# A change to a kernel

A Trainium2 kernel in raw Bass. Each change is traced through the code before it is run; then its result is given, and at the end why.

## The inputs

From the reference program:

~~~python
kernel_name = 'mk_flamingo_gated_d2_seqx_r8_46d71f'
~~~

The reference program's inputs, by name, type and shape:

~~~text
x: float32 [8, 100, 256]
ctx_512: float32 [8, 1444, 64]
g_xattn: float32 [2]
g_ffn: float32 [2]
L0_xattn_Wq: float32 [256, 256]
L0_xattn_Wkv_expand: float32 [512, 64]
L0_xattn_Wout: float32 [256, 256]
L0_ffn_router_w: float32 [8, 256]
L0_ffn_gate_up_proj: float32 [8, 256, 1024]
L0_ffn_down_proj: float32 [8, 512, 256]
L0_ffn_shared_gate_w: float32 [256, 512]
L0_ffn_shared_up_w: float32 [256, 512]
L0_ffn_shared_down_w: float32 [512, 256]
L1_xattn_Wq: float32 [2048, 256]
L1_xattn_w_kc_q: float32 [16, 128, 192]
L1_xattn_w_kc_kv: float32 [16, 128, 64]
L1_xattn_W_qr: float32 [16, 192, 64]
L1_xattn_W_kr: float32 [16, 64, 64]
L1_xattn_Wo: float32 [256, 2048]
L1_ffn_ln1_w: float32 [256]
L1_ffn_ln2_w: float32 [256]
L1_ffn_Wq: float32 [256, 4096]
L1_ffn_Wk: float32 [256, 512]
L1_ffn_Wv: float32 [256, 512]
L1_ffn_Wo: float32 [4096, 256]
L1_ffn_Wr: float32 [256, 32]
L1_ffn_expert_bias: float32 [32]
L1_ffn_Wg: float32 [32, 256, 128]
L1_ffn_Wu: float32 [32, 256, 128]
L1_ffn_Wd: float32 [32, 128, 256]
L1_ffn_Wsg: float32 [256, 128]
L1_ffn_Wsu: float32 [256, 128]
L1_ffn_Wsd: float32 [128, 256]
~~~

## The kernel

This version passes the check below. Parts that the changes do not touch are left out, as marked.

~~~python
import concourse.bass as bass
from concourse import mybir
from contextlib import ExitStack
fp32 = mybir.dt.float32
fp32r = mybir.dt.float32r
bf16 = mybir.dt.bfloat16
u32 = mybir.dt.uint32
ALU = mybir.AluOpType
ACT = mybir.ActivationFunctionType
AX = mybir.AxisListType
def flamingo(nc, a, out, scratch, sorted_x, sorted_y):
    P = 128
    B, S, D = a["ctx_T"].shape[0], a["rope_q"].shape[2], a["xT"].shape[0]
    T = B * S
    NC = D // P
    HALF = T // 2
    HB = B // 2
    SK, DC = a["ctx_T"].shape[2], a["ctx_T"].shape[1] // 2
# ... lines 19 to 27 left out
    H1 = a["L1_xattn_w_kc_qT"].shape[1]
    QB = a["L1_xattn_w_kc_qT"].shape[2]
    QH = QB // 2
# ... lines 31 to 33 left out
    HQ = H1 * S
# ... lines 35 to 46 left out
    with ctx:
# ... lines 48 to 52 left out
        hT = sb("hT", [P, NC, T])
# ... lines 54 to 76 left out
        zerof = sb("zerof", [P, D])
# ... lines 78 to 80 left out
        PS = ctx.enter_context(nc.psum_tensor("PS", [P, 8, 512], fp32))
        st = ExitStack()
        wq0T = sb("wq0T", [P, NC, D], stack=st)
        wo0T = sb("wo0T", [P, NC, D], stack=st)
        wkv0T = sb("wkv0T", [DC, 2 * D], stack=st)
        c0T = sb("c0T", [DC, T], stack=st)
        q0T = sb("q0T", [P, NC, T], stack=st)
        k0T = sb("k0T", [P, NC, T], stack=st)
        v0 = sb("v0", [S, B, D], stack=st)
# ... lines 90 to 92 left out
        att0 = dict(D=sb("d0", [S, 3, HPC, S], stack=st), P=sb("p0", [S, 2, HPC, S], stack=st),
                    T=sb("pt0", [S, 2, HPC, S], stack=st), mx=sb("mx0", [S, 2, HPC], stack=st),
# ... lines 95 to 129 left out
        htok = sb("htok", [S, B, D], stack=st)
        xs = sb("xs", [P, 4, D], stack=st)
# ... lines 132 to 135 left out
        yt = sb("yt", [P, 4, D], stack=st)
        back = sb("back", [S, B, D], stack=st)
# ... lines 138 to 141 left out
        wsd = sb("wsd", [P, SL0, D], stack=st)
        wdn = sb("wdn", [P, E0, SL0, D], stack=st)
# ... lines 144 to 146 left out
        HI = 4
        w2p = sb("w2p", [P, H1 // 2, D], stack=st)
        qs = sb("qs", [P, B, H1, S], fp32r, stack=st)
# ... lines 150 to 153 left out
        kcosN = sb("kcosN", [KP, KT, DC], stack=st)
        ksinN = sb("ksinN", [KP, KT, DC], stack=st)
        kvn = sb("kvn", [KP, 2, KT, DC], stack=st)
        kvs = rstd[0:KP, 0:KT * DC].rearrange("p (t d) -> p t d", d=DC)
        st2 = ExitStack()
        wqhT = sb("wqhT", [P, 2, HI, NC, P], stack=st2)
        kcq = sb("kcq", [P, 2, HI, QB], stack=st2)
        wqrT = sb("wqrT", [DC, 2, HI, 2, QH], stack=st2)
        wkrT = sb("wkrT", [DC, 2, HI, 2, DC], stack=st2)
        wohT = sb("wohT", [P, 2, HI, D], stack=st2)
        kckv = sb("kckv", [P, 2, HI, DC], stack=st2)
        wp = sb("wp", [QH, H1, 2, P], stack=st2)
        ropeq = sb("ropeq", [QH, 4, S], stack=st2)
        qhk = sb("qhk", [P, 2, HALF], stack=st2)
        qlo = sb("qlo", [P, 2, HALF], fp32r, stack=st2)
        rp = sb("rp", [QH, 2, 4, HALF], stack=st2)
        rr = sb("rr", [QH, 2, 2, HALF], stack=st2)
# ... lines 171 to 173 left out
        kl2 = sb("kl2", [DC + 2, 2, SK], fp32r, stack=st3)
        qm2 = sb("qm2", [DC + 2, 2, HQ], fp32r, stack=st3)
        prob = sb("prob", [KP, RING, 2, GC], stack=st3)
        ones = sb("ones", [KP, DC], stack=st3)
        keep = sb("keep", [DC + 2, 1], stack=st3)
# ... lines 179 to 182 left out
        accp = [t.rearrange("p (g n) -> p g n", g=2) for t in (xc[0:KP, 0], hT[0:KP, 1])]
        accd = xc[0:KP, 1].rearrange("p (g n) -> p g n", g=2)
        craw, crec, csum = sq[:, 0, 0:GC], sq[:, 0, GC:2 * GC], sq[:, 1, 0:GC]
        cx = hT[:, 0].rearrange("p (j s) -> p j s", s=S)
# ... lines 187 to 197 left out
        wo2 = sb("wo2", [P, HG, D], stack=st2)
        wqh = sb("wqh", [P, NC, HG * P], fp32r, stack=st2)
        wql = sb("wql", [P, NC, HG * P], fp32r, stack=st2)
        woh = sb("woh", [P, HG, D], fp32r, stack=st2)
        wol = sb("wol", [P, HG, D], fp32r, stack=st2)
# ... lines 203 to 254 left out
        xa = {k: sem(f"xa_{k}") for k in ("rope", "f", "fe", "fd", "qh", "qhe", "qb", "rp", "rr", "qp",
# ... lines 256 to 261 left out
        XQ = 2 * H1
        fs.update(hs=xa["qh"], wqh=xa["qhi"], wql=xa["qlo"], woh=xa["qhe"], wol=xa["qst"], ol=xa["qb"])
# ... lines 264 to 270 left out
        NA = H1 // HI
# ... lines 272 to 288 left out
        def unit_columns(m):
            return slice(m * P, m * P + P) if m < MT - 1 else slice(HQ - P, HQ)
# ... lines 291 to 302 left out
        def half(h):
            return slice(h * HALF, (h + 1) * HALF)
        def toks(b):
            return slice(b * S, (b + 1) * S)
        @block.sync
        def _(sp):
# ... lines 309 to 325 left out
            sp.dma_start(sorted_x.rearrange("(n p) d -> p n d", p=P), zerof[:, None, :].to_broadcast([P, NT, D])).then_inc(ms0["zero"], 16)
# ... lines 327 to 342 left out
                if halves:
                    sp.dma_start(m["wf"][:, slot, 4, :], down[:, 0, :]).then_inc(ld, 16)
                    sp.dma_start(m["wf"][:, slot, 5, :], down[:, 1, :]).then_inc(ld, 16)
                else:
                    sp.dma_start(m["wf"][:, slot, 4:6, :], down).then_inc(ld, 16)
            m1 = moe1
            for w, src in ((wsg, "L0_ffn_shared_gate_w"), (wsu, "L0_ffn_shared_up_w"), (wsd, "L0_ffn_shared_down_w")):
                sp.dma_start(w[:], a[src].rearrange("(c p) n -> p c n", p=P)).then_inc(ms0["wsh"], 16)
            for e in range(E0):
                sp.dma_start(wdn[:, e], dn0[e]).then_inc(ms0["wdn"], 16)
            end_stage(sp, ST_N1)
            def load_tile(i):
                sp.dma_start(xs[:, i % 4, :], sorted_x[i * P:(i + 1) * P, :]).then_inc(ms0["ld"][i % 4], 16)
            def store_tile(i):
                sp.wait_ge(ms0["ye"], i + 1)
                sp.dma_start(sorted_y[i * P:(i + 1) * P, :], yt[:, i % 4, :]).then_inc(ms0["st"][i % 4], 16)
            sp.wait_ge(ms0["sc"], 16 * B)
            for i in range(4):
                load_tile(i)
            for i in range(NT):
                if i + 4 < NT:
                    sp.wait_ge(ms0["xt"], i + 1)
                    load_tile(i + 4)
                store_tile(i)
            end_stage(sp, ST_MOE0)
            for n in range(4):
                sp.dma_start(ropeq[:, n, :], a["rope_q"][n]).then_inc(xa["rope"], 16)
            def load_folds(t):
                hs, j, ld = slice(t * HI, (t + 1) * HI), t % 2, xl["ldf"][t % 2]
                sp.dma_start(wqrT[:, j].rearrange("r h c q -> r h (c q)"), a["L1_xattn_W_qrT"][:, hs, :]).then_inc(ld, 16)
                sp.dma_start(wkrT[:, j].rearrange("r h c q -> r h (c q)"), a["L1_xattn_W_krT"][:, hs, :]).then_inc(ld, 16)
                sp.dma_start(wohT[:, j], a["L1_xattn_WoT"][:, hs, :]).then_inc(ld, 16)
                sp.dma_start(kckv[:, j], a["L1_xattn_w_kc_kvT"][:, hs, :]).then_inc(ld, 16)
            def load_queries(t):
                hs, j, ld = slice(t * HI, (t + 1) * HI), t % 2, xl["ldq"][t % 2]
                sp.dma_start(wqhT[:, j].rearrange("p h c k -> p h (c k)"), a["L1_xattn_WqT"][:, hs, :]).then_inc(ld, 16)
                sp.dma_start(kcq[:, j], a["L1_xattn_w_kc_qT"][:, hs, :]).then_inc(ld, 16)
            for t in range(2):
                load_folds(t)
                load_queries(t)
            end_stage(sp, ST_N2)
            def load_turned(b):
                sp.dma_start(krt[:], a["ctx_T"][b]).then_inc(xb["ldt"], 16)
                sp.dma_start(ksw1[:], a["ctx_Tswap"][b]).then_inc(xb["ldt"], 16)
# ... lines 387 to 400 stand in the diff
            for b in range(-1, B):
                if b + 2 < B:
                    sp.wait_ge(xb["kl"], 3 * (b + 2))
                    load_turned(b + 2)
                if 0 <= b < B - 1:
                    sp.wait_ge(xb["nrot"], 3 * (b + 1))
                    if b > 0:
                        sp.wait_ge(xb["pv"], 4 * b)
                    load_values(b + 1)
                if b + 1 < B:
                    sp.wait_ge(xb["free"], slots_before_rows(b + 1))
                    for r, src in ((DC, nmh), (DC + 1, nml)):
                        row = qm2.bitcast(fp32)[r:r + 1, (b + 1) % 2, :]
                        body, tail = src.bitcast(fp32)[0:MT - 1, :], src.bitcast(fp32)[MT - 1:MT, MT * P - HQ:P]
                        sp.dma_start(row[:, 0:(MT - 1) * P].rearrange("o (m n) -> o m n", n=P), body).then_inc(xb["qm"], 16)
                        sp.dma_start(row[:, (MT - 1) * P:HQ], tail).then_inc(xb["qm"], 16)
            end_stage(sp, ST_XB)
            sp.dma_start(wk2[:], a["L1_ffn_Wk"].rearrange("(c p) n -> p c n", p=P)).then_inc(fs["ldk"], 16)
            sp.dma_start(wv2[:], a["L1_ffn_Wv"].rearrange("(c p) n -> p c n", p=P)).then_inc(fs["ldk"], 16)
            for n in range(2):
                sp.dma_start(rope2[:, n, :], a["rope_f"][n]).then_inc(fs["ldk"], 16)
            wq2_d = a["L1_ffn_Wq"].rearrange("(c p) n -> p c n", p=P)
            wo2_d = a["L1_ffn_Wo"].rearrange("(g h p) n -> g p h n", p=P, h=HG)
            def load_wq2(t):
                sp.dma_start(wq2[:], wq2_d[:, :, t * (HG * P):(t + 1) * (HG * P)]).then_inc(fs["ldq"], 16)
            def load_wo2(t):
                sp.dma_start(wo2[:], wo2_d[t]).then_inc(fs["ldo"], 16)
            load_wq2(0)
            load_wo2(0)
            for t in range(ST_N3, ST_F):
                end_stage(sp, t)
            for t in range(1, G2):
                sp.wait_ge(fs["wql"], XQ + t * HG)
                load_wq2(t)
                sp.wait_ge(fs["wol"], XQ + t * HG)
                load_wo2(t)
            end_stage(sp, ST_F)
            wg1 = a["L1_ffn_Wg"].rearrange("e (c p) n -> e p c n", p=P)
            wu1 = a["L1_ffn_Wu"].rearrange("e (c p) n -> e p c n", p=P)
            wd1 = a["L1_ffn_Wd"].rearrange("e p (m n) -> e p m n", n=P)
            def load_routing(v, j):
                sp.dma_start(m1["wb"][:, j, :], scratch[bass.ds(v + E0, 1), :].to_broadcast([P, T])).then_inc(ms1["ld"][j], 16)
            def load1(it, first):
                for j in range(4):
# ... lines 445 to 461 left out
            for n in range(2 * NC):
                sp.wait_ge(done, n + 1)
                sp.dma_start(out_d[n // 2][:, half(n % 2)], xT[:, n // 2, half(n % 2)]).then_inc(stored, 16)
# ... lines 465 to 467 left out
        def _(pool):
            pool.memset(ident[:], 0.0).then_inc(made, 1)
            pool.memset(mean_w[:], 1.0 / D).then_inc(made, 1)
# ... lines 471 to 501 left out
            def normalise(m, n0, u):
# ... lines 503 to 505 left out
                pool.tensor_tensor(m["P"][:, u % 2], m["D"][:, u % 3],
# ... lines 507 to 552 left out
            def rotate_turned(b, n):
                g, k = n // 3, n % 3
                cols = slice(SEG[g][0], SEG[g][0] + SEG[g][1])
# ... lines 556 to 560 left out
                elif k == 1:
# ... lines 562 to 565 left out
            def rotate_values(b, k):
# ... lines 567 to 571 left out
                elif k == 1:
# ... lines 573 to 576 left out
            for u in range(2 * H1):
# ... lines 578 to 584 left out
                elif u in (25, 27, 29):
# ... lines 586 to 591 left out
            pool.affine_select(out=keep[:], in_=keep[:], compare_op=ALU.is_ge, fill=0.0, base=DC - 1,
# ... lines 593 to 632 left out
            def low_query_weights(m):
                v = slice(m % HG * P, (m % HG + 1) * P)
# ... lines 635 to 666 left out
        def _(act):
# ... lines 668 to 680 left out
            def norm(t, src):
                n = 2 * SQUARES.index(t)
                act.activation(warm[:, n:n + 1] if n < 8 else warm[:, 1:2], epsc[:, 0:1], ACT.Sqrt)
                for h in range(2):
# ... lines 685 to 689 left out
                    act.activation(sq[:, :, half(h)], inp[:, :, half(h)], ACT.Square).then_inc(ns["sq"], 1)
# ... lines 691 to 693 left out
            for c in range(NC):
                for h in range(2):
                    act.wait_ge(p0["q"], c * 2 + h + 1)
                    act.activation(q0T[:, c, half(h)], PS[:, c * 2 + h, 0:HALF], ACT.Copy).then_inc(p0["qe"], 1)
            for b in range(0, B, 2):
                act.wait_ge(p0["v"], b // 2 + 1)
                act.activation(v0[:, b:b + 2, :], PS[0:S, b // 2, :].rearrange("p (b n) -> p b n", b=2),
                               ACT.Copy)
            end_stage(act, ST_PROJ0)
            def exps(m, n0, u, scale):
                act.wait_ge(at["sub"], n0 + u + 1)
                act.activation(m["D"][:, u % 3], m["D"][:, u % 3], ACT.Exp, scale=scale).then_inc(at["exp"], 1)
            def keep_transposed(m, n0, u):
# ... lines 707 to 709 left out
                act.activation(m["T"][:, u % 2].rearrange("p (k h) s -> p k (h s)", k=2), PS[0:S, 4:6, 0:4 * S],
                               ACT.Copy).then_inc(at["pte"], 1)
            def keep0(u):
                act.wait_ge(at["pv"], u + 1)
                act.activation(o0T[:, u % NC, toks(u // NC)], PS[:, 6 + u % 2, 0:S], ACT.Copy).then_inc(at["pve"], 1)
# ... lines 715 to 728 left out
            for b in range(B):
                act.wait_ge(ro0["tt"], b // 2 + 1)
                act.activation(htok[:, b, :], PS[0:S, 4 + b // 2, (b % 2) * D:(b % 2 + 1) * D], ACT.Copy,
# ... lines 732 to 737 left out
            def keep_tokens(i):
# ... lines 739 to 741 left out
                act.activation(xsT[:, i % 2].rearrange("p c n -> p (c n)"), PS[:, 4 * (i % 2) + 3, 0:D], ACT.Copy).then_inc(ms0["xe"], 1)
# ... lines 743 to 746 left out
                act.activation(sgt[:, i % 2], PS[:, 4 * (i % 2), 0:I0], ACT.Silu).then_inc(ms0["sg"], 1)
            def keep_hidden(i):
                act.wait_ge(ms0["at"], i + 1)
                if i >= 2:
                    act.wait_ge(ms0["y"], i - 1)
                act.activation(actT[:, i % 2].rearrange("p j n -> p (j n)"), PS[:, 4 * (i % 2) + 2, 0:I0], ACT.Copy).then_inc(ms0["ae"], 1)
            for k in range(SL0):
                shared_gate(k, (1, 3)[k % 2])
            keep_tokens(0)
            for i in range(NT):
                tile_gate(i)
                if i >= 1:
                    keep_hidden(i - 1)
                if i + 1 < NT:
                    keep_tokens(i + 1)
            shared_gate(SL0, 0)
            keep_hidden(NT - 1)
            for k in range(1, SL0):
                shared_gate(SL0 + k, 4 * (k % 2))
            end_stage(act, ST_MOE0)
            norm("n2", None)
            end_stage(act, ST_N2)
            def high_weights(m, ms, v, slot, turn, first, each):
                act.wait_ge(ms["ld"][slot], turn * each)
                if not first:
                    act.wait_ge(ms["d"], 2 * v - 6)
                act.activation(m["wh"][:, slot], m["wf"][:, slot], ACT.Copy).then_inc(ms["whi"], 1)
            def gate(m, ms, n, k, first):
                act.wait_ge(ms["gu"], n + 1)
                if not first:
                    act.wait_ge(ms["act"], n - 1)
                act.activation(m["sg"][:, k % 2], PS[:, 2 * (k % 2), 0:HALF], ACT.Silu).then_inc(ms["sg"], 1)
            def high_act(m, ms, n, k, first, ready="aw"):
                act.wait_ge(ms[ready], n + 1)
                if not first:
                    act.wait_ge(ms["d"], n - 3)
                act.activation(m["ah"][:, k % 4], m["act"][:, k % 4], ACT.Copy).then_inc(ms["ah"], 1)
            def slices(m, ms, va, count, first, each, turn0, begin=0, final=False):
                for j in range(begin, count):
                    v = va + j
                    for q in range(2):
                        k = 2 * j + q
                        n = 2 * va + k
                        gate(m, ms, n, k, first and k < 2)
                        if not (first and k == 0):
# ... lines 792 to 806 stand in the diff
                    dst = qs[:, (u % 2) * HB:(u % 2) * HB + HB, u // 2, :]
                    act.activation(dst[0:DC], PS[0:DC, 6 + u % 2, 0:HALF].rearrange("p (b s) -> p b s", s=S), ACT.Copy).then_inc(xa["qhi"], 1)
                    if u >= 2:
                        act.wait_ge(xa["qst"], u - 1)
                    act.activation(qlo[DC:P, u % 2], PS[DC:P, 6 + u % 2, 0:HALF], ACT.Copy).then_inc(xa["qlo"], 1)
            end_stage(act, ST_XA)
            def high_keys(b, g):
                cols = slice(SEG[g][0], SEG[g][0] + SEG[g][1])
                act.wait_ge(xb["rot"], 9 * b + 3 * g + 3)
                if b >= 2:
                    act.wait_ge(xb["s"], SP_ * (b - 1))
                act.activation(kth[:, b % 2, cols], krt[:, cols], ACT.Copy).then_inc(xb["kth"], 1)
            def high_queries(b):
                if b >= 2:
                    act.wait_ge(xb["s"], SP_ * (b - 1))
                if b == 0:
                    act.wait_ge(xb["z"], 3)
                act.activation(qm2[:, b % 2], qs[0:DC + 2, b].rearrange("p h s -> p (h s)"), ACT.Copy,
                               scale=keep[:, 0:1]).then_inc(xb["q2"], 1)
            def probabilities(b, s):
                n, k = b * SP_ + s, key_rows(s % KT)
                act.wait_ge(xb["s"], n + 1)
                if n >= RING:
                    m = n - RING
                    i, t = m // KT, m % KT
                    act.wait_ge(xb["pv"], m // 6 + 1)
                    if ADDS[t] is None:
                        act.wait_ge(xb["ad"], 3 * i + (2 if t == KT - 1 else 1))
                    else:
                        act.wait_ge(xb["ap"], 8 * i + ADDS[t])
                act.activation(prob[0:k, n % RING], PS[0:k, 2 * (n % 2):2 * (n % 2) + 2, 0:GC], ACT.Exp).then_inc(xb["ex"], 1)
            def keep_context(i):
                act.wait_ge(xb["pv"], 2 * i + 2)
                if i >= 1:
                    act.wait_ge(xb["cx"], i)
                act.activation(craw, PS[:, 7, 0:GC], ACT.Copy).then_inc(xb["raw"], 1)
            def keep_sums(i, k):
                act.wait_ge(xb["fill"], k + 1)
                if i >= 1:
                    act.wait_ge(xb["inv"], 4 * i)
                act.activation(csum, PS[:, 4 + k % 3, 0:GC], ACT.Copy).then_inc(xb["sums"], 1)
            high_keys(0, 0)
            high_queries(0)
            high_keys(0, 1)
# ... lines 851 to 874 left out
            for n in range(2 * G2):
# ... lines 876 to 878 left out
                for lo, hi in ((slice(0, H), slice(H, P)), (slice(H, P), slice(0, H))):
                    act.activation(ksw[lo, n % 4], PS[hi, n, 0:HALF], ACT.Copy).then_inc(fs["kw"], 1)
            for b in range(B):
                act.wait_ge(fs["v"], b + 1)
                act.activation(v2[:, b, :], PS[0:S, b, :], ACT.Copy).then_inc(fs["ve"], 1)
            def swap_queries(n):
# ... lines 885 to 888 left out
                act.activation(qsw[0:H, n % 2], PS[H:P, bank, 0:HALF], ACT.Copy).then_inc(fs["qw"], 1)
                act.activation(qsw[H:P, n % 2], PS[0:H, bank, 0:HALF], ACT.Copy).then_inc(fs["qw"], 1)
# ... lines 891 to 893 left out
            def keep_turned2(v):
# ... lines 895 to 897 left out
                act.activation(pt2[:, v % 2], PS[0:S, 2, 0:4 * S], ACT.Copy).then_inc(at["pte"], 1)
            def keep_values2(v):
# ... lines 900 to 906 left out
                act.activation(o2h[:, y % 3, :, b % HB, :], PS[:, 3, 0:4 * S].rearrange("p (h s) -> p h s", s=S),
                               ACT.Copy).then_inc(at["pve"], 1)
            def high_query_weights(m):
                g, n = m // HG, m % HG
                v = slice(n * P, (n + 1) * P)
# ... lines 912 to 914 left out
                act.activation(wqh[:, :, v], wq2[:, :, v], ACT.Copy).then_inc(fs["wqh"], 1)
            def high_output_weights(m):
# ... lines 917 to 920 left out
                act.activation(woh[:, h], wo2[:, h], ACT.Copy).then_inc(fs["woh"], 1)
# ... lines 922 to 941 left out
            act.activation(moe1["hh"][:], h1[:], ACT.Copy).then_inc(ms1["hh"], 1)
            act.wait_ge(ms1["ld"][0], 48)
            act.activation(moe1["wh"][:, 0], moe1["wf"][:, 0], ACT.Copy).then_inc(ms1["whi"], 1)
            act.wait_ge(ro2["lg"], 1)
            act.activation(sc2[:], PS[0:S, 0, 0:B * E1].rearrange("p (b e) -> p b e", e=E1), ACT.Sigmoid).then_inc(ro2["sig"], 1)
            for h in range(2):
                act.wait_ge(ro2["t"], h + 1)
                act.activation(rT2[:, half(h)], PS[0:E1, 2 + h, 0:HALF], ACT.Copy).then_inc(ro2["te"], 1)
# ... lines 950 to 961 left out
        def _(dve):
            def centre(t, src):
                for h in range(2):
                    dve.wait_ge(ns["mean"], 2 * ROOTS.index(t) + h + 1)
                    dve.tensor_tensor(xc[:, :, half(h)], src[:, :, half(h)],
# ... lines 967 to 972 left out
            def scale(t, src, dst, w=None):
                r, bank = 2 * ROOTS.index(t), 6 if t == "r0" else 4
                for h in range(2):
                    dve.wait_ge(ns["bc"], r + h + 1)
                    if w is None:
                        last = dve.tensor_tensor(dst[:, :, half(h)], src[:, :, half(h)],
# ... lines 979 to 981 left out
                    else:
                        if t == "r0":
                            dve.wait_ge(ns["ms"], 3 + h)
                        for c in range(NC):
                            dve.scalar_tensor_tensor(dst[:, c, half(h)], src[:, c, half(h)], ln_w[:, w, c:c + 1],
# ... lines 987 to 993 left out
            norm("n0", xT, hT)
            end_stage(dve, ST_N0)
            for c in range(NC):
                for h in range(2):
                    dve.wait_ge(p0["k"], c * 2 + h + 1)
                    dve.tensor_copy(k0T[:, c, half(h)], PS[:, 4 + c * 2 + h, 0:HALF])
            end_stage(dve, ST_PROJ0)
            def shift(m, n0, u):
# ... lines 1002 to 1007 left out
                dve.tensor_tensor(m["D"][:, u % 3].rearrange("p (k h) s -> p k h s", k=2), banks,
                                  m["mx"][:, u % 2].rearrange("p (k h) -> p k h", k=2)[:, :, :, None].to_broadcast([S, 2, 4, S]),
                                  ALU.subtract).then_inc(at["sub"], 1)
            def inverse_sum(m, n0, u):
                dve.wait_ge(at["exp"], n0 + u + 1)
                dve.tensor_reduce(m["mx"][:, u % 2], m["D"][:, u % 3], AX.X, ALU.add).then_inc(at["sum"], 1)
# ... lines 1014 to 1023 left out
            def residual(done, base, gcol):
                for c in range(NC):
                    for h in range(2):
                        if done is not None:
                            dve.wait_ge(done, c * 2 + h + 1)
                        dve.scalar_tensor_tensor(xT[:, c, half(h)], PS[:, base + 2 * c + h, 0:HALF], gates[:, gcol:gcol + 1],
                                                 xT[:, c, half(h)], ALU.mult, ALU.add)
# ... lines 1031 to 1033 left out
            norm("n1", xT, hT)
# ... lines 1035 to 1085 left out
            def keep_output(i):
# ... lines 1087 to 1089 left out
                dve.tensor_copy(yt[:, i % 4, :], PS[:, 4 * (i % 2) + 3, D:2 * D]).then_inc(ms0["ye"], 1)
            def moe_residual(h, bank, ready, count):
                dve.wait_ge(ready, count)
                for c in range(NC):
                    dve.scalar_tensor_tensor(xT[:, c, half(h)], PS[:, bank + c, 0:HALF], gates[:, 2:3], xT[:, c, half(h)],
                                             ALU.mult, ALU.add).then_inc(ms0["res"], 1)
            for k in range(SL0):
                shared_product(k, (2, 7)[k % 2])
            moe_residual(0, 4, ms0["sd"], SL0)
            for i in range(NT):
                tile_product(i)
                if i >= 2:
                    keep_output(i - 2)
            shared_product(SL0, 1)
            keep_output(NT - 2)
            shared_product(SL0 + 1, 5)
            keep_output(NT - 1)
            for k in range(2, SL0):
                shared_product(SL0 + k, 4 * (k % 2) + 1)
            moe_residual(0, 6, ms0["cb"], 1)
            moe_residual(1, 2, ms0["cb"], 2)
            end_stage(dve, ST_MOE0)
            norm("n2", xT, hT)
            end_stage(dve, ST_N2)
            def product(m, ms, n, k, first, slot=None, q=None):
                dve.wait_ge(ms["sg"], n + 1)
                if not first:
                    dve.wait_ge(ms["d"], n - 3)
                if slot is None:
                    dve.tensor_tensor(m["act"][:, k % 4], m["sg"][:, k % 2], PS[:, 2 * (k % 2) + 1, 0:HALF], ALU.mult).then_inc(ms["act"], 1)
                else:
                    dve.tensor_tensor(m["aw"][:, k % 2], m["sg"][:, k % 2], PS[:, 2 * (k % 2) + 1, 0:HALF], ALU.mult).then_inc(ms["act"], 1)
                    dve.wait_ge(ms["act"], n + 1)
                    dve.tensor_tensor(m["act"][:, k % 4], m["aw"][:, k % 2], m["wb"][:, slot, half(q)], ALU.mult).then_inc(ms["aw"], 1)
            def low_act(m, ms, n, k):
                dve.wait_ge(ms["ah"], n + 1)
                dve.tensor_tensor(m["al"][:, k % 4], m["act"][:, k % 4], m["ah"][:, k % 4].bitcast(fp32),
                                  ALU.subtract).then_inc(ms["al"], 1)
            def slices(m, ms, va, count, first, weighted, begin=0):
                for j in range(begin, count):
                    for q in range(2):
                        k = 2 * j + q
                        n = 2 * va + k
                        product(m, ms, n, k, first and k < 4, j % 4 if weighted else None, q)
# ... lines 1134 to 1143 stand in the diff
                    dve.wait_ge(xa["qb"], u + 1)
                    if u >= 2:
                        dve.wait_ge(xa["rr"], 2 * u - 2)
                    bl = 2 + 2 * (u % 2)
                    lo = PS[0:QH, bl, 0:HALF].rearrange("p (b s) -> p b s", s=S)
                    hi = PS[0:QH, bl + 1, 0:HALF].rearrange("p (b s) -> p b s", s=S)
                    o = [rp[:, u % 2, n].rearrange("p (b s) -> p b s", s=S) for n in range(4)]
                    dve.tensor_tensor(o[0], lo, cosl, ALU.mult).then_inc(xa["rp"], 1)
                    dve.tensor_tensor(o[1], hi, sinl, ALU.mult).then_inc(xa["rp"], 1)
                    dve.tensor_tensor(o[2], hi, cosh, ALU.mult).then_inc(xa["rp"], 1)
                    dve.tensor_tensor(o[3], lo, sinh, ALU.mult).then_inc(xa["rp"], 1)
                w = u - 2
                if w >= 0:
                    dve.wait_ge(xa["qlo"], w + 1)
                    dst = qs[:, (w % 2) * HB:(w % 2) * HB + HB, w // 2, :]
                    dve.tensor_tensor(dst[DC:P], PS[DC:P, 6 + w % 2, 0:HALF].rearrange("p (b s) -> p b s", s=S),
                                      qlo[DC:P, w % 2].bitcast(fp32).rearrange("p (b s) -> p b s", s=S),
                                      ALU.subtract).then_inc(xa["qst"], 1)
            end_stage(dve, ST_XA)
            slot, freed = iter(range(1 << 20)), iter(range(1, 1 << 20))
            def low_keys(b, g):
                cols = slice(SEG[g][0], SEG[g][0] + SEG[g][1])
                dve.wait_ge(xb["kth"], 3 * b + g + 1)
                dve.tensor_tensor(kl2[0:DC, b % 2, cols], krt[0:DC, cols], kth[0:DC, b % 2, cols].bitcast(fp32),
                                  ALU.subtract).then_inc(xb["kl"], 1)
            def maximum(u):
                k, g, m = next(slot), u // MT, u % MT
                dve.wait_ge(xb["fill"], k + 1)
                dve.tensor_reduce(mx3[:, m, g:g + 1], PS[:, 4 + k % 3, 0:SEG[g][1]], AX.X, ALU.max).then_inc(xb["free"], 1)
                return next(freed)
            def negative_maxima(b, k):
                dve.wait_ge(xb["free"], k)
                dve.tensor_reduce(nmx[:], mx3[:], AX.X, ALU.max, negate=True).then_inc(xb["nmx"], 1)
            def maxima_rows(b):
                k = next(slot)
                dve.wait_ge(xb["fill"], k + 1)
                if b >= 1:
                    dve.wait_ge(xb["qm"], 64 * b)
                dve.tensor_copy(nmh[:], PS[0:MT, 4 + k % 3, 0:P]).then_inc(xb["nmh"], 1)
                dve.wait_ge(xb["nmh"], b + 1)
                dve.tensor_tensor(nml[:], PS[0:MT, 4 + k % 3, 0:P], nmh[:].bitcast(fp32), ALU.subtract).then_inc(xb["free"], 1)
                next(freed)
            def add_probabilities(i, s):
                if s == 8:
                    n = i * KT + 7
                    dve.wait_ge(xb["ex"], n + 1)
                    dve.tensor_tensor(accd, prob[:, (n - 4) % RING], prob[:, n % RING], ALU.add).then_inc(xb["ad"], 1)
                elif s == 0:
# ... lines 1192 to 1215 left out
            dve.memset(kl2[DC:DC + 2].bitcast(fp32), 1.0).then_inc(xb["one"], 1)
# ... lines 1217 to 1266 left out
            def split_inputs(h):
                dve.tensor_copy(h1h[:, :, half(h)], h1[:, :, half(h)]).then_inc(fs["hs"], 1)
                dve.wait_ge(fs["hs"], XQ + 2 * h + 1)
                dve.tensor_tensor(h1l[:, :, half(h)], h1[:, :, half(h)], h1h[:, :, half(h)].bitcast(fp32),
                                  ALU.subtract).then_inc(fs["hs"], 1)
            split_inputs(0)
            for n in range(2 * G2):
                k_ = kr[:, n // 2, half(n % 2)].rearrange("p (b s) -> p b s", s=S)
# ... lines 1275 to 1303 left out
            def add_outputs(x, c):
                dve.wait_ge(fs["o"], 3 * x + c + 2)
                r = R[:, c, half(x % 2)]
# ... lines 1307 to 1360 left out
            for c in range(NC):
                for h in range(2):
                    n = 2 * c + h
                    dve.scalar_tensor_tensor(xT[:, c, half(h)], PS[:, 4 + n, 0:HALF], gates[:, 3:4], xT[:, c, half(h)],
# ... lines 1365 to 1367 left out
        def _(pe):
# ... lines 1369 to 1380 left out
            def norm(t, src):
                n = 2 * SQUARES.index(t)
                if src is not None:
                    for h in range(2):
                        for c in range(NC):
                            last = mm(PS[:, h, 0:HALF], mean_w[:], src[:, c, half(h)], start=(c == 0), stop=(c == NC - 1))
# ... lines 1387 to 1398 left out
            for c in range(NC):
                for h in range(2):
                    for i in range(NC):
                        last = mm(PS[:, c * 2 + h, 0:HALF], wq0T[:, i, c * P:(c + 1) * P], hT[:, i, half(h)],
                                  start=(i == 0), stop=(i == NC - 1))
                    last.then_inc(p0["q"], 1)
            for c in range(NC):
                for h in range(2):
                    mm(PS[:, 4 + c * 2 + h, 0:HALF], wkv0T[:, c * P:(c + 1) * P], c0T[:, half(h)],
                       start=True, stop=True).then_inc(p0["k"], 1)
            for b in range(0, B, 2):
                pe.wait_ge(p0["qe"], b // 2 + 1)
                for i in range(2):
                    last = mm(PS[0:S, b // 2, i * D:(i + 1) * D], c0T[:, toks(b + i)], wkv0T[:, D:2 * D], start=True, stop=True)
# ... lines 1413 to 1449 left out
            for c in range(NC):
                for h in range(2):
                    for i in range(NC):
                        last = mm(PS[:, c * 2 + h, 0:HALF], wo0T[:, i, c * P:(c + 1) * P], o0T[:, i, half(h)],
# ... lines 1454 to 1468 left out
            for b in range(B):
                for c in range(NC):
                    last = mm(PS[0:S, 0, b * E0:(b + 1) * E0], hT[:, c, toks(b)], rwT[:, c, :], start=(c == 0), stop=(c == NC - 1))
            last.then_inc(ro0["lg"], 1)
            for b in range(B):
                for c in range(NC):
                    last = pe.transpose(PS[0:S, 4 + b // 2, (b % 2) * D + c * P:(b % 2) * D + (c + 1) * P], hT[:, c, toks(b)], ident[:])
# ... lines 1476 to 1487 left out
            def shared_hidden(n, h, bg, bu):
                k = n % SL0
                for w, bank in ((wsg, bg), (wsu, bu)):
                    for c in range(NC):
                        last = mm(PS[:, bank, 0:HALF], w[:, c, k * P:(k + 1) * P], hT[:, c, half(h)], start=(c == 0), stop=(c == NC - 1))
# ... lines 1493 to 1522 left out
            def tile_down(i, e):
# ... lines 1524 to 1526 left out
                for j in range(SL0):
                    rhs = wdn[:, bass.ds(e, 1), j, :].rearrange("p o n -> p (o n)")
                    last = mm(PS[:, 4 * (i % 2) + 3, D:2 * D], actT[:, i % 2, j, :], rhs, start=(j == 0), stop=(j == SL0 - 1))
# ... lines 1530 to 1569 left out
            tile_down(NT - 1, tile_expert[NT - 1])
            pe.wait_ge(ms0["ae"], NT)
            pe.wait_ge(ms0["ye"], NT - 1)
            for k in range(SL0):
                shared_down(SL0 + k, 2, stop=False)
                if k + 2 < SL0:
                    shared_hidden(SL0 + k + 2, 1, *((0, 1), (4, 5))[k % 2])
            pe.wait_ge(ms0["ye"], NT)
            combine(0, 6, True)
            combine(1, 2, False)
            end_stage(pe, ST_MOE0)
            norm("n2", xT)
            end_stage(pe, ST_N2)
            def split3(out_, wh, wl, mh, ml, start, stop):
                mm(out_, wh, mh, start=start, stop=False)
                mm(out_, wh, ml, start=False, stop=False)
                return mm(out_, wl, mh, start=False, stop=stop)
            def hidden(m, ms, n, k, j, v, q, first):
                if q == 0:
                    pe.wait_ge(ms["wlo"], v + 1)
                if not first:
                    pe.wait_ge(ms["act"], n - 1)
                for t in range(2):
                    for c in range(NC):
                        last = split3(PS[:, 2 * (k % 2) + t, 0:HALF], m["wh"][:, j % 4, 2 * t + c], m["wl"][:, j % 4, 2 * t + c],
                                      m["hh"][:, c, half(q)], m["hl"][:, c, half(q)], c == 0, c == NC - 1)
                last.then_inc(ms["gu"], 1)
            def down(m, ms, n, k, j, q, stop=False):
                pe.wait_ge(ms["al"], n + 1)
                for c in range(NC):
                    last = split3(PS[:, 4 + 2 * c + q, 0:HALF], m["wh"][:, j % 4, 4 + c], m["wl"][:, j % 4, 4 + c],
                                  m["ah"][:, k % 4], m["al"][:, k % 4], False, stop)
                last.then_inc(ms["d"], 1)
            def slices(m, ms, va, count, first, final=False):
                for j in range(count):
                    for q in range(2):
                        k = 2 * j + q
                        n = 2 * va + k
                        hidden(m, ms, n, k, j, va + j, q, first and k < 2)
                        if not (first and k < 2):
                            down(m, ms, n - 2, k - 2, (j - 1) % 4, q)
                if final:
                    for q in range(2):
                        down(m, ms, 2 * (va + count - 1) + q, 2 * (count - 1) + q, count - 1, q, stop=True)
# ... lines 1614 to 1650 stand in the diff
                                  start=True, stop=True)
                    last.then_inc(xa["qb"], 1)
# ... lines 1653 to 1664 stand in the diff
                k = len(held)
                if k >= 3:
                    pe.wait_ge(*held[k - 3])
                held.append(emptied_by)
                return 4 + k % 3
            freed = iter(range(1, 1 << 20))
            def queries_keys(b, u):
                g, m = u // MT, u % MT
                cols, keys = unit_columns(m), slice(SEG[g][0], SEG[g][0] + SEG[g][1])
                if m == 0:
                    pe.wait_ge(xb["kth"], 3 * b + g + 1)
                    pe.wait_ge(xb["kl"], 3 * b + g + 1)
                if u == 0:
                    pe.wait_ge(xb["one"], 1)
                    pe.wait_ge(xb["q2"], b + 1)
                bank = PS[:, next_slot((xb["free"], next(freed))), 0:SEG[g][1]]
                mm(bank, qs[:, b].rearrange("p h s -> p (h s)")[:, cols], kth[:, b % 2, keys], start=True, stop=False)
                mm(bank, qm2[:, b % 2, cols], kl2[:, b % 2, keys], start=False, stop=True).then_inc(xb["fill"], 1)
            def maxima_turned(b):
                k = next_slot((xb["free"], next(freed)))
                pe.wait_ge(xb["nmx"], b + 1)
                pe.transpose(PS[0:MT, k, 0:P], nmx[:], ident[:]).then_inc(xb["fill"], 1)
            def scores(b, s):
                n, hp, t = b * SP_ + s, s // KT, s % KT
                keys = slice(t * KP, t * KP + key_rows(t))
                if s == 0:
                    pe.wait_ge(xb["qm"], 64 * (b + 1))
                if n >= 2:
                    pe.wait_ge(xb["ex"], n - 1)
                for g in range(2):
                    mm(PS[0:key_rows(t), 2 * (n % 2) + g, 0:GC], kth[:, b % 2, keys],
                       qs[:, b, 8 * hp + 4 * g:8 * hp + 4 * g + 4].rearrange("p h s -> p (h s)"), start=True, stop=False)
                for g in range(2):
                    last = mm(PS[0:key_rows(t), 2 * (n % 2) + g, 0:GC], kl2[:, b % 2, keys],
                              qm2[:, b % 2, (2 * hp + g) * GC:(2 * hp + g + 1) * GC], start=False, stop=True)
                last.then_inc(xb["s"], 1)
            def values(c):
                b, i = c // 4, c // 2
                if c % 4 == 0:
                    pe.wait_ge(xb["nrot"], 3 * (b + 1))
                if c % 2 == 0 and i >= 1:
                    pe.wait_ge(xb["raw"], i)
                pe.wait_ge(xb["ex"], 6 * c + 6)
                for n in range(6 * c, 6 * c + 6):
                    t = n % KT
                    for g in range(2):
                        last = mm(PS[g * DC:g * DC + DC, 7, 0:GC], kvn[0:key_rows(t), b % 2, t], prob[0:key_rows(t), n % RING, g],
                                  start=(t == 0), stop=(t == KT - 1))
                last.then_inc(xb["pv"], 1)
            def probability_sums(i):
                k = next_slot((xb["sums"], i + 1))
                pe.wait_ge(xb["ad"], 3 * i + 3)
                for g in range(2):
                    last = mm(PS[g * DC:g * DC + DC, k, 0:GC], ones[:], accd[:, g], start=True, stop=True)
                last.then_inc(xb["fill"], 1)
            def project(b):
                k = next_slot((xb["free"], next(freed)))
                pe.wait_ge(xb["cx"], 2 * b + 2)
                for c in range(NC):
                    for p in range(H1 // 2):
                        last = mm(PS[:, k, c * S:(c + 1) * S], w2p[:, p, c * P:(c + 1) * P], cx[:, p], start=(p == 0), stop=(p == H1 // 2 - 1))
# ... lines 1726 to 1752 left out
            for n in range(2 * G2):
                g, q = n // 2, n % 2
                for c in range(NC):
                    last = mm(PS[:, n, 0:HALF], wk2[:, c, g * P:(g + 1) * P], h1[:, c, half(q)], start=(c == 0), stop=(c == NC - 1))
# ... lines 1757 to 1762 left out
            def queries2(n):
# ... lines 1764 to 1773 left out
                v = slice(m * P, (m + 1) * P)
                for c in range(NC):
                    mm(PS[:, query_bank(n), 0:HALF], wqh[:, c, v], h1h[:, c, half(h)], start=(c == 0), stop=False)
                    mm(PS[:, query_bank(n), 0:HALF], wqh[:, c, v], h1l[:, c, half(h)], start=False, stop=False)
                    last_ = mm(PS[:, query_bank(n), 0:HALF], wql[:, c, v], h1h[:, c, half(h)], start=False, stop=(c == NC - 1))
# ... lines 1779 to 1808 left out
            def outputs2(x, j):
# ... lines 1810 to 1819 left out
                for i in range(2):
                    h = 4 * k + j % 2 * 2 + i
                    y, v = (2 * x + k) % 3, slice(c * P, (c + 1) * P)
# ... lines 1823 to 1854 left out
def kernel(**inputs):
# ... lines 1856 to 1862 left out
    B, S, D = inputs["x"].shape
    SK, DC = inputs["ctx_512"].shape[1:]
    KT = 12
    KP = -(-SK // KT)
    QB = inputs["L1_xattn_w_kc_q"].shape[2]
    H1, P = inputs["L1_xattn_w_kc_q"].shape[0:2]
    arg = {k: np.asarray(v) for k, v in inputs.items()}
    ctx = arg.pop("ctx_512")
    def swap(t):
        return np.concatenate([t[..., DC // 2:], t[..., :DC // 2]], axis=-1)
    def turned(t):
        return np.concatenate([np.swapaxes(t, -1, -2)] * 2, axis=-2)
    def tiled(t):
        pad = np.zeros(t.shape[:-2] + (KT * KP - SK, DC), np.float32)
        t = np.concatenate([t, pad], axis=-2)
        return np.swapaxes(t.reshape(t.shape[:-2] + (KT, KP, DC)), -3, -2)
    laid = {
        "ctx_T": turned(ctx), "ctx_Tswap": turned(swap(ctx)), "ctx_N": tiled(ctx), "ctx_Nswap": tiled(swap(ctx)),
        "xT": arg.pop("x").reshape(B * S, D).T,
        "ctx0T": ctx[:, :S].reshape(B * S, DC).T,
# ... lines 1883 to 1886 left out
        "L1_xattn_WqT": arg.pop("L1_xattn_Wq").reshape(H1, P, D // P, P).transpose(3, 0, 2, 1).reshape(P, H1, D),
# ... lines 1888 to 1891 left out
        "L1_xattn_WoT": arg.pop("L1_xattn_Wo").T.reshape(H1, P, D).transpose(1, 0, 2),
# ... lines 1893 to 1895 left out
    sk_, ck_ = (np.repeat(t, 2, axis=-1) for t in rope(SK, DC))
    sk_ = sk_ * np.where(np.arange(DC) < DC // 2, -1, 1).astype(np.float32)
# ... lines 1898 to 1908 left out
    out = nc.dram_tensor("out_0", (D, B * S), fp32, kind="ExternalOutput").ap()
    scratch = nc.dram_tensor("routing", (64, B * S), fp32, kind="Internal").ap()
    rows = (B * S // P + inputs["L0_ffn_gate_up_proj"].shape[0]) * P
    sorted_x, sorted_y = (nc.dram_tensor(n, (rows, D), fp32, kind="Internal").ap() for n in ("sorted_x", "sorted_y"))
    flamingo(nc, aps, out, scratch, sorted_x, sorted_y)
    r = run_bass_kernel_spmd(nc, [arrays], core_ids=[0])
    return r.results[0]["out_0"].T.reshape(B, S, D)
~~~

## The check

Each version is built for the chip and then run in the instruction-level simulator with its race detector on. The run must end, and the outputs must be finite and agree with the reference within bounds. A version can fail by a data race, a semaphore race, a deadlock, NaN or inf, wrong values, a read of memory that it has not written, or a refusal by the build. The simulator fills memory that was never written with NaN and refuses most reads of bytes that still belong to an earlier tile.

## Change 1, to the kernel above

~~~diff
--- before.py
+++ after.py
@@ -387,14 +387,13 @@
             def load_values(b):
                 sp.dma_start(kvn[:, b % 2], a["ctx_N"][b]).then_inc(xb["ldn"], 16)
                 sp.dma_start(kvs, a["ctx_Nswap"][b]).then_inc(xb["ldn"], 16)
-            for t in range(2, NA):
-                sp.wait_ge(xa["f"], (t - 1) * HI)
-                load_folds(t)
             for tab, src in ((kcosT, "rope_kcosT"), (ksinT, "rope_ksinT"), (kcosN, "rope_kcosN"), (ksinN, "rope_ksinN")):
                 sp.dma_start(tab[:], a[src]).then_inc(xb["tab"], 16)
             load_turned(0)
             load_values(0)
             for t in range(2, NA):
+                sp.wait_ge(xa["f"], (t - 1) * HI)
+                load_folds(t)
                 sp.wait_ge(xa["qb"], (t - 1) * (2 * HI))
                 load_queries(t)
             end_stage(sp, ST_XA)
@@ -792,15 +791,20 @@
                             high_act(m, ms, n - 1, (k - 1) % 8, first and k < 5)
                         if q == 0 and not (final and j == count - 1):
                             high_weights(m, ms, v + 1, (j + 1) % 4, turn0 + (j + 1) // 4 + 1, first and j < 3, each)
-            for h in range(H1):
+            def keep_fold(h):
                 act.wait_ge(xa["f"], h + 1)
-                act.activation(wp[:, h].rearrange("p c n -> p (c n)"), PS[0:QH, 4 + 2 * (h % 2), 0:2 * P], ACT.Copy).then_inc(xa["fe"], 1)
+                half_ = slice(DC * (h % 8 // 4), DC * (h % 8 // 4) + DC)
+                act.activation(wp[:, h].rearrange("p c n -> p (c n)"), PS[0:QH, 1, 0:2 * P], ACT.Copy).then_inc(xa["fe"], 1)
+                act.activation(w2p[half_, 4 * (h // 8) + h % 4, :], PS[half_, 1, 2 * P:2 * P + D], ACT.Copy).then_inc(xa["fd"], 1)
+            keep_fold(0)
             for s in range(2 * H1 + 3):
+                if s % 2 == 1 and s // 2 + 1 < H1:
+                    keep_fold(s // 2 + 1)
                 if s < 2 * H1:
                     act.wait_ge(xa["qh"], s + 1)
                     if s >= 2:
                         act.wait_ge(xa["qb"], s - 1)
-                    act.activation(qhk[:, s % 2], PS[:, s % 2, 0:HALF], ACT.Copy).then_inc(xa["qhe"], 1)
+                    act.activation(qhk[:, s % 2], PS[:, 0, 0:HALF], ACT.Copy).then_inc(xa["qhe"], 1)
                 u = s - 3
                 if u >= 0:
                     act.wait_ge(xa["qp"], u + 1)
@@ -1134,10 +1138,6 @@
                         if not (first and k == 0):
                             low_act(m, ms, n - 1, (k - 1) % 8)
             cosl, sinl, cosh, sinh = (ropeq[:, n, None, :].to_broadcast([QH, HB, S]) for n in range(4))
-            for h in range(H1):
-                half_ = slice(DC * (h % 8 // 4), DC * (h % 8 // 4) + DC)
-                dve.wait_ge(xa["f"], h + 1)
-                dve.tensor_copy(w2p[half_, 4 * (h // 8) + h % 4, :], PS[half_, 5 + 2 * (h % 2), 0:D]).then_inc(xa["fd"], 1)
             dve.wait_ge(xa["rope"], 64)
             for u in range(2 * H1 + 2):
                 if u < 2 * H1:
@@ -1614,37 +1614,34 @@
             def open_sums():
                 for b in range(4, 8):
                     mm(PS[:, b, 0:HALF], zerob[:, 0:P], zerob[:], start=True, stop=False)
-            for h in range(H1):
+            def fold(h):
                 t, j, i = h // HI, (h // HI) % 2, h % HI
-                bq = 2 * (h % 2)
                 if i == 0:
                     pe.wait_ge(xl["ldf"][j], 64 * (t // 2 + 1))
-                if h >= 2:
-                    pe.wait_ge(xa["fe"], h - 1)
-                    pe.wait_ge(xa["fd"], h - 1)
+                if h >= 1:
+                    pe.wait_ge(xa["fe"], h)
+                    pe.wait_ge(xa["fd"], h)
                 for c in range(2):
-                    mm(PS[0:QH, 4 + bq, c * P:(c + 1) * P], wqrT[:, j, i, c, :], wkrT[:, j, i].rearrange("p a d -> p (a d)"),
+                    mm(PS[0:QH, 1, c * P:(c + 1) * P], wqrT[:, j, i, c, :], wkrT[:, j, i].rearrange("p a d -> p (a d)"),
                        start=True, stop=True)
                 half_ = slice(DC * (h % 8 // 4), DC * (h % 8 // 4) + DC)
-                mm(PS[half_, 5 + bq, 0:D], kckv[:, j, i], wohT[:, j, i], start=True, stop=True).then_inc(xa["f"], 1)
+                mm(PS[half_, 1, 2 * P:2 * P + D], kckv[:, j, i], wohT[:, j, i], start=True, stop=True).then_inc(xa["f"], 1)
+            fold(0)
             for s in range(2 * H1 + 2):
                 if s < 2 * H1:
                     h, q = s // 2, s % 2
                     if s % (2 * HI) == 0:
                         pe.wait_ge(xl["ldq"][(h // HI) % 2], 32 * (h // (2 * HI) + 1))
-                    if s >= 2:
-                        pe.wait_ge(xa["qhe"], s - 1)
+                    if s >= 1:
+                        pe.wait_ge(xa["qhe"], s)
                     for c in range(NC):
-                        last = mm(PS[:, s % 2, 0:HALF], wqhT[:, (h // HI) % 2, h % HI, c, :], hT[:, c, half(q)], start=(c == 0), stop=(c == NC - 1))
+                        last = mm(PS[:, 0, 0:HALF], wqhT[:, (h // HI) % 2, h % HI, c, :], hT[:, c, half(q)], start=(c == 0), stop=(c == NC - 1))
                     last.then_inc(xa["qh"], 1)
                 u = s - 1
                 if 0 <= u < 2 * H1:
                     pe.wait_ge(xa["qhe"], u + 1)
                     if u >= 2:
                         pe.wait_ge(xa["rp"], 4 * u - 4)
-                    elif u == 0:
-                        pe.wait_ge(xa["fe"], H1)
-                        pe.wait_ge(xa["fd"], H1)
                     h = u // 2
                     for c in range(2):
                         last = mm(PS[0:QH, 2 + 2 * (u % 2) + c, 0:HALF], kcq[:, (h // HI) % 2, h % HI, c * QH:(c + 1) * QH], qhk[:, u % 2],
@@ -1653,12 +1650,16 @@
                 u = s - 2
                 if u >= 0:
                     pe.wait_ge(xa["rr"], 2 * u + 2)
+                    if u % 2 == 0:
+                        pe.wait_ge(xa["fe"], u // 2 + 1)
                     if u >= 2:
                         pe.wait_ge(xa["qst"], u - 1)
                         pe.wait_ge(xa["qhi"], u - 1)
                     for c in range(2):
                         last = mm(PS[:, 6 + u % 2, 0:HALF], wp[:, u // 2, c, :], rr[:, u % 2, c], start=(c == 0), stop=(c == 1))
                     last.then_inc(xa["qp"], 1)
+                if s % 2 == 0 and s // 2 + 1 < H1:
+                    fold(s // 2 + 1)
             end_stage(pe, ST_XA)
             held = []
             def next_slot(emptied_by):
~~~

### Trace

1. The diff, hunk by hunk.
 - SP: the loop that ran `load_folds(2)` and `load_folds(3)` first is merged into the `load_queries` loop. Tables, `load_turned(0)` and `load_values(0)` now come before it. Semaphores: `xa["f"]`, `xa["qb"]`, `xl["ldf"]`, `xl["ldq"]`, `xb["tab"]`, `xb["ldt"]`, `xb["ldn"]`.
 - ACT: `keep_fold(h)` copies bank 1 columns 0:2P into `wp` (inc `fe`) and columns 2P:2P+D into `w2p` (inc `fd`). It is called once before the loop, then on odd s. `qhk` now always comes from bank 0.
 - DVE: the `w2p` copy loop and its `f` waits go.
 - PE: `fold(h)` targets bank 1 only, called before the loop and at the end of even s. The query product uses bank 0 only and waits `qhe >= s`.
 - PE: the `fe`/`fd >= H1` waits at u == 0 go. A wait `fe >= u//2+1` appears before the `wp` product.

2. Shapes. The proj stage puts `4 + c * 2 + h` into eight banks, and pairs of D columns share a bank (`D:2 * D`), so D = 256 and NC = 2. Bank 1 then holds 0:256 for the two 128-column products and 256:512 for the third. That is exactly 512 fp32, one bank. `w2p` index `4 * (h // 8) + h % 4` with H1 = 16 (the scores use `8*hp+4*g` and `w2p` has H1//2 pairs) spans 0..7. No new operand crosses the bank.

3. Written bits in bank 1. All three products of `fold` use `start=True, stop=True`. The Trainium skill's PSUM page says that a first matmul clears bits, not data, over the bank and its quadrants. Could the third product destroy the first two? Only bits are cleared, and no product in bank 1 accumulates. The query product accumulates over c in bank 0, a different zero region. The products in banks 2 to 7 are untouched by bank 1's clears. Closed.

4. Reuse of bank 1. `fold(h)` waits `fe >= h` and `fd >= h` for h >= 1, so both ACT reads of fold h-1 are finished. `keep_fold(h)` waits `f >= h+1`, an increment on the third product. PE matmuls complete in program order, so the first two products are also in place. PE does not write bank 1 again until both reads are done, so no collision follows. DVE no longer reads any fold bank.

5. Reuse of bank 0. PE at s waits `qhe >= s`, the ACT copy of s-1. ACT waits `qh >= s+1`. At s = 0 the bank is first used after `end_stage(pe, ST_N2)`. At s = 1, `qhe >= 1`; at s = 31, `qhe >= 31`. Single buffered and ordered. `qhk[:, s % 2]` is still guarded by `qb >= s-1`.

6. Do banks 4 to 7 still need the removed `fe`/`fd` wait? It protected the kcq outputs in banks 4, 5 and the `wp` products in 6, 7 against fold reads. Folds no longer use those banks. DVE reads of banks 2 to 5 are still ordered by `rp >= 4u-4`, and banks 6, 7 by `qst` and `qhi >= u-1`.

7. `wp` before use. The product of u reads `wp[:, u // 2]`. For even u PE waits `fe >= u//2+1`: u = 0 gives 1, u = 14 gives 8, u = 30 gives 16. For odd u the preceding even u has waited for the same head. Closed.

8. Deadlock between PE and ACT, first trips. PE: `fold(0)` gives f = 1, s = 0 gives qh = 1, then `fold(1)` waits fe, fd >= 1. ACT: `keep_fold(0)` needs f = 1 and gives both, then qhe = 1. PE's `fold(1)` gives f = 2. ACT s = 1: `keep_fold(1)` needs f >= 2, present; then it needs qh >= 2. PE s = 1 waits qhe >= 1, present, and gives qh = 2. It goes on to qb for u = 0.

9. Middle trip, s = 14. PE waits qhe >= 14 (ACT trip 13), qb work for u = 13, then u = 12: rr >= 26, fe >= 7, qst and qhi >= 11. ACT reaches qhi = 11 in trip 13 (u = 10), which needs qp >= 11 from PE trip 12. DVE's qst = 11 comes in its trip 12, needing qb >= 13 from PE trip 13 and qlo >= 11 from ACT trip 13. Then `fold(8)` waits fe, fd >= 8, given by `keep_fold(7)` at ACT s = 13. ACT s = 15 calls `keep_fold(8)` with f >= 9, which PE gives at the end of s = 14. In ACT trip 14 the waits on PE are qh >= 15 and qb >= 13, then qp >= 12; PE trips 14, 13 and 13 give them. In general ACT trip s needs PE trips up to s, and PE trip s needs ACT trips up to s-1. No cycle.

10. Last trips. PE calls fold for even s with s//2+1 < 16, so s = 28 gives `fold(15)`. ACT calls `keep_fold(15)` at s = 29. Both produce h = 1..15 once each. Trips past 31 involve no fold.

11. SP order against PE. `load_folds(2)` waits f >= 4, met at the end of PE s = 4. `load_queries(2)` waits qb >= 8, met at s = 8. `load_folds(3)` waits f >= 8, met at s = 12; `load_queries(3)` waits qb >= 16, met at s = 16. Consumers: `fold(8)` at s = 14 needs `ldf[0] >= 128`; s = 16 needs `ldq[0] >= 64`; `fold(12)` at s = 22 needs `ldf[1] >= 128`; s = 24 needs `ldq[1] >= 64`. Every producer wait is met at an earlier PE trip than its consumer.

12. Overwrite of fold slots. `load_folds(2)` writes slot 0, read by folds 0..3; f >= 4 marks fold 3 complete. `load_folds(3)` writes slot 1, read by folds 4..7; f >= 8 covers it. Each `ldf[j]` has its next four DMAs issued only after the previous 64 were waited for, so no two groups mix.

13. Early table and context loads. Is something still using `kvs`, an alias of `rstd`, when `load_values(0)` no longer follows f >= 8? SP runs `end_stage(sp, ST_N2)` first. The old f waits belonged only to folds of the same stage. The body of `end_stage` and the placement of `krt` and the turned tables are left out. Pool's rotations start at u = 7 and see these loads earlier, not later.

14. `w2p` at its reader. PE no longer waits fd = 16; `fold(15)` waits 15 only. `project(b)` reads all of `w2p` in the next stage. Does anything order head 15's copy? ACT runs `end_stage(act, ST_XA)` after it. That call must cover writes without an increment of their own: the `v0` copies precede `end_stage(act, ST_PROJ0)` with none, and the next stage reads them. The last copy also has later ACT copies behind it whose `qhi` PE waits for (`qhi >= 30`), and the queue is FIFO. Closed as far as the printed lines go.

15. ACT operands. Copy from PSUM fp32 to SBUF fp32 with the same partitions on both sides, starting at 0 or 64, is legal. ACT may read PSUM. Values match the former DVE copy apart from the engine. `fs.update` reuses qh, qhe, qb, qhi, qlo and qst; their totals stay 32, matching `XQ`. `fe` and `fd` are not reused there and total 16 each.

16. Weighing. No fault was found in bank reuse, counts or cycles. The riskiest new access is the third product sharing bank 1 with two live outputs and ACT reads. It is closed by `pe.wait_ge(xa["fe"], h)` and `pe.wait_ge(xa["fd"], h)`. The residual risk lies in the unseen `end_stage` and aliases of early-loaded buffers. The forecast is a pass.

Verdict before the run: it passes the check (chance of passing: 88 in 100).

### Result

The version passed the check. It also gave the right result on a Trainium2 chip.

## Why change 1 passed

A near version failed with a data race:

~~~text
PsumBankConflict: PSUM bank conflict (core 0): Activation READ(PS) and the earlier DVE READ(PS) both use PSUM bank 1, partitions 0-31, and nothing orders them: the earlier instruction is DVE instruction #164 and engine Activation is only synchronized with DVE instructions through #163.
Prior Instruction I-4894 : DVE TensorCopy wait:S[xa_f]>=1 out=[dt.float32@w2p_set:[[2048, 64], [1, 256]]] in=[dt.float32@PS_set+768:[[4096, 64], [1, 256]]]  update:S[xa_fd]++1
Current Instruction I-2189 : ACT Activation wait:S[xa_f]>=1 out=[dt.float32@wp_set:[[4096, 96], [1, 256]]] in=[dt.float32@PS_set+512:[[4096, 96], [1, 256]], 0, 1, 0] func=ActivationFunctionType.Copy  update:S[xa_fe]++1
~~~

From that version to this one:

~~~diff
--- before.py
+++ after.py
@@ -794,5 +794,7 @@
             def keep_fold(h):
                 act.wait_ge(xa["f"], h + 1)
+                half_ = slice(DC * (h % 8 // 4), DC * (h % 8 // 4) + DC)
                 act.activation(wp[:, h].rearrange("p c n -> p (c n)"), PS[0:QH, 1, 0:2 * P], ACT.Copy).then_inc(xa["fe"], 1)
+                act.activation(w2p[half_, 4 * (h // 8) + h % 4, :], PS[half_, 1, 2 * P:2 * P + D], ACT.Copy).then_inc(xa["fd"], 1)
             keep_fold(0)
             for s in range(2 * H1 + 3):
@@ -1137,13 +1139,6 @@
                             low_act(m, ms, n - 1, (k - 1) % 8)
             cosl, sinl, cosh, sinh = (ropeq[:, n, None, :].to_broadcast([QH, HB, S]) for n in range(4))
-            def keep_output_fold(h):
-                half_ = slice(DC * (h % 8 // 4), DC * (h % 8 // 4) + DC)
-                dve.wait_ge(xa["f"], h + 1)
-                dve.tensor_copy(w2p[half_, 4 * (h // 8) + h % 4, :], PS[half_, 1, 2 * P:2 * P + D]).then_inc(xa["fd"], 1)
-            keep_output_fold(0)
             dve.wait_ge(xa["rope"], 64)
             for u in range(2 * H1 + 2):
-                if u % 2 == 0 and u // 2 + 1 < H1:
-                    keep_output_fold(u // 2 + 1)
                 if u < 2 * H1:
                     dve.wait_ge(xa["qb"], u + 1)
~~~

The riskiest place is bank 1, which now holds both outputs of a fold: columns 0 to 255 for `wp` and 256 to 511 for `w2p`. Both copies have to read it once `xa["f"]` reaches h + 1.

In this version both copies are ACT instructions, one after the other in `keep_fold`, so no second engine reads bank 1. PE rewrites the bank only after `pe.wait_ge(xa["fe"], h)` and `pe.wait_ge(xa["fd"], h)`.

The near version left the `w2p` copy on DVE. Its message names DVE #164, a TensorCopy reading `PS_set+768`, and the ACT Activation reading `PS_set+512`. Both wait only for `xa_f` >= 1, and both use bank 1, partitions 0-31. The columns differ and both accesses are reads, yet nothing orders them. The differing lines are exactly `keep_output_fold` with its calls, and the `half_` line and the second activation in `keep_fold`.

The rule comes from the message, and the Trainium skill's PSUM page agrees: two engines on one bank and quadrant collide, reads against reads included. In the kernel before the change the two outputs lay in separate banks, `4 + 2 * (h % 2)` and `5 + 2 * (h % 2)`, so ACT and DVE could copy them at the same time. This version also passed on the chip; the near version on a chip is not run.

The trace in hindsight. The forecast was right. Step 4 decided it: both reads of bank 1 are on ACT, PE waits for both counts, and "DVE no longer reads any fold bank". It did not spell out that two unordered reads would already be a fault, which is what the near version shows. Steps 8 to 11 rightly excluded a cycle; their trip numbers recount correctly. 

Step 13 rested on left-out lines (the Pool rotations, the body of `end_stage`), and step 14 partly on `end_stage`. The pass settles both doubts for this program in the simulator. H1 = 16 in step 2 was inferred; the message's `w2p` row of 2048 elements, 8 blocks of 256, agrees.

To carry over. When a change packs outputs of separate PSUM banks into one bank, check which engines evacuate it: two engines reading the same bank and quadrant need an order between them even if their columns are disjoint, or one engine should do both copies.
